# A change to a kernel

A Trainium2 kernel in raw Bass. Each change is traced through the code before it is run; then its result is given, and at the end why.

## The inputs

From the reference program:

~~~python
kernel_name = 'mk_seq_postln_d1_jaxref_r8_6acab3'
~~~

The reference program's inputs, by name, type and shape:

~~~text
L0_attn_x: float32 [4, 1024, 128]
L0_attn_W1: float32 [128, 128]
L0_attn_b1: float32 [128]
L0_attn_W2: float32 [128, 128]
L0_attn_b2: float32 [128]
L0_attn_W3: float32 [128, 128]
L0_attn_b3: float32 [128]
L0_attn_W4: float32 [128, 128]
L0_attn_b4: float32 [128]
L0_ffn_gate_w: float32 [64, 128]
L0_ffn_gate_bias: float32 [64]
L0_ffn_We_gate: float32 [64, 128, 64]
L0_ffn_We_up: float32 [64, 128, 64]
L0_ffn_We_down: float32 [64, 64, 128]
L0_ffn_Ws_gate: float32 [128, 64]
L0_ffn_Ws_up: float32 [128, 64]
L0_ffn_Ws_down: float32 [64, 128]
~~~

## The kernel

This version passes the check below. Parts that the changes do not touch are left out, as marked.

~~~python
from contextlib import ExitStack
import concourse.bass as bass
from concourse import mybir
F32 = mybir.dt.float32
F32R = mybir.dt.float32r
ALU = mybir.AluOpType
ACT = mybir.ActivationFunctionType
AX = mybir.AxisListType
P = 128
HALF = 512
EPS = 1e-5
ROUTE_SCALE = 2.5
TOP_GROUPS = 4
# ... lines 14 to 20 stand in the diff
    GROUPS = 8
    PER_GROUP = E // GROUPS
    NT = S // P
    NH = S // HALF
    TPH = HALF // P
    PAIRS = E // 2
    QP = PAIRS + 1
    STEPS = QP * NH
    SCALE = float(D) ** -0.5
    assert D == P and NH == 2 and E == 64 and w_pairs.shape[0] == QP and PAIRS % UNROLL == 0
    ctx = ExitStack()
    with ctx:
        def sb(name, shape, dt=F32):
# ... lines 34 to 41 stand in the diff
        bo_row = sb("bo_row", [P, P])
        bv_spread = sb("bv_spread", [P, P])
        b_row = sb("b_row", [P, P])
        gwT = sb("gwT", [P, E])
        gbias = sb("gbias", [P, E])
        minus_half = sb("minus_half", [P, TPH])
        x_tok = sb("x_tok", [P, NT, D])
        xT = sb("xT", [P, S])
# ... lines 50 to 58 left out
        oT = sb("oT", [P, 2, 2 * P])
        x_b = sb("x_b", [P, NT, D])
        x_res = sb("x_res", [P, NT, D])
        x1 = sb("x1", [P, NT, D])
# ... lines 63 to 66 left out
        x1T = sb("x1T", [P, S])
        x1T_hi = sb("x1T_hi", [P, 2, S], F32R)
        x1T_lo = sb("x1T_lo", [P, 2, S], F32R)
        exp_neg = sb("exp_neg", [P, NT, E])
        sig = sb("sig", [P, NT, E])
        biased = sb("biased", [P, NT, GROUPS, PER_GROUP])
        hi4, lo4 = (sb(n, [P, NT, GROUPS, 4]) for n in ("hi4", "lo4"))
# ... lines 74 to 82 stand in the diff
        w_tok = sb("w_tok", [P, NT, E])
        wT = sb("wT", [E, S])
# ... lines 85 to 87 left out
        dn_hi = sb("dn_hi", [P, 2, P], F32R)
        dn_lo = sb("dn_lo", [P, 2, P], F32R)
# ... lines 90 to 93 left out
        hid_hi = sb("hid_hi", [P, 2, HALF], F32R)
        hid_lo = sb("hid_lo", [P, 2, HALF], F32R)
        yT = sb("yT", [P, NH, HALF])
        bn2 = sb("bn2", [P, NT, 6])
        mv2 = sb("mv2", [P, NT, 2])
        var_eps2 = sb("var_eps2", [P, NT])
        rstd2 = sb("rstd2", [P, NT])
        y_out = sb("y_out", [P, NT, D])
        ps = ctx.enter_context(nc.psum_tensor("ps", [P, 8, HALF], F32))
        SCORES = (0, 2)
        TURN = (4, 5)
        PV, PROJ = 6, 7
        GATE, UP, SUM = (0, 1), (2, 3), (6, 7)
        PER, FIRST, sem = {}, {}, {}
# ... lines 108 to 116 stand in the diff
            pv_ps=NT // 2, oT_sb=NT // 2, proj_ps=NT // 2, inv_sb=NT // 2, res_sb=NT, bn_sb=NT, mv_sb=NT, ve_sb=NH, rstd_sb=NH, x1_sb=NT,
            x1T_ps=2, x1T_sb=2, x1T_hi_sb=2, x1T_lo_sb=2, logit_ps=1, exp_sb=1, w_ready=1, wT_ps=2, wT_sb=2,
            gu_hi_sb=QP, gu_lo_sb=QP, dn_hi_sb=QP, dn_lo_sb=QP, gu_ps=STEPS, silu_sb=STEPS, m1_sb=STEPS, m2_sb=STEPS,
            hid_hi_a=QP, hid_hi_d=QP, hid_lo_sb=STEPS, dn_ps=STEPS,
            yT_sb=NH, yt_ps=NH, bn2_sb=NT, mv2_sb=NT, ve2_sb=NH, rstd2_sb=NH,
# ... lines 122 to 130 left out
        def upto(name, b, k):
            return sem[name], b * PER[name] + k + FIRST[name]
        def cols(bank, t):
            return ps[:, bank, t * P:(t + 1) * P]
        def tile(m, t):
            return m[:, t * P:(t + 1) * P]
        def half(m, h):
            return m[:, h * HALF:(h + 1) * HALF]
        def split3(to, lhs, rhs, start=True, stop=True):
            nc.tensor.matmul(to, lhs[0], rhs[0], start=start, stop=False)
            nc.tensor.matmul(to, lhs[0], rhs[1], start=False, stop=False)
# ... lines 142 to 163 stand in the diff
                for k in range(2):
                    row = w_scratch[b, 2 * q - 2 + k, :].rearrange("(o s) -> o s", o=1)
                    sp.dma_start(w_spread[k * F:(k + 1) * F, slot, :], row.to_broadcast([F, S])).then_inc(sem[f"spread_in{slot}"], 16)
# ... lines 167 to 175 left out
            def experts(b):
# ... lines 177 to 185 left out
                refill(b, PAIRS, 0)
                sp.wait_ge(*upto("dn_lo_sb", b, QP))
# ... lines 188 to 194 stand in the diff
                sp.wait_ge(*upto("xb_sb", b, 1))
                hold(sp)
                load_x(b + 1)
                experts(b)
# ... lines 199 to 213 stand in the diff
                    if m == 0 and is_third_or_later(a):
                        pe.wait_ge(*upto("y_sb", a - 1, 0))
                    if m:
                        pe.wait_ge(*upto("oT_sb", a, m))
                    pe.wait_ge(*upto("pT_lo_sb", a, 4 * (m + 1)))
                for t in range(part * TPH, (part + 1) * TPH):
                    mm = split3(ps[:, PV, 0:2 * P], (v_hi[:, t, :], v_lo[:, t, :]),
# ... lines 221 to 232 stand in the diff
                for h in range(NH):
# ... lines 234 to 259 stand in the diff
                        for n in ("q_hi", "q_lo", "k_hi", "k_lo"):
                            pe.wait_ge(*upto(n, a, 2))
                    if j >= 2:
                        pe.wait_ge(*upto("probs_sb", a, j - 1))
                    for h in range(NH):
                        mm = split3(ps[:, SCORES[j % 2] + h, :], (tile(qT_hi, j), tile(qT_lo, j)), (half(kT_hi, h), half(kT_lo, h)))
                    mm.then_inc(sem["score_ps"], 1)
                def turn_probs(j):
                    pe.wait_ge(*upto("probs_sb", a, j + 1))
                    for h in range(NH):
                        if j == 0:
                            pe.wait_ge(*upto("v_lo_sb", a, h + 1))
                        else:
                            pe.wait_ge(*upto("pT_lo_sb", a, 2 * j - 1 + h))
# ... lines 274 to 306 stand in the diff
                    if c == 0:
                        pe.wait_ge(*upto("gu_hi_sb", b, q + 1))
                        pe.wait_ge(*upto("gu_lo_sb", b, q + 1))
                    if not is_first(q):
                        pe.wait_ge(*upto("silu_sb", b, NH * q + c - 1))
# ... lines 312 to 324 stand in the diff
                    else:
                        pe.wait_ge(*upto("y_sb", b, 0))
# ... lines 327 to 329 left out
                def pair(q, k, between=None):
                    for c in range(NH):
                        gate_up(q, (k + 1) % UNROLL, c)
# ... lines 333 to 350 stand in the diff
                    if ahead and k == 1:
                        turn_x1(b + 1, 0)
# ... lines 353 to 358 left out
                for k in range(UNROLL):
                    pair(UNROLL * (bodies - 1) + 1 + k, k)
# ... lines 361 to 386 stand in the diff
                act.wait_ge(*upto("pv_ps", a, m + 1))
                if m >= 2:
                    act.wait_ge(*upto("proj_ps", a, m - 1))
                copy(oT[:, m % 2, :], ps[:, PV, 0:2 * P]).then_inc(sem["oT_sb"], 1)
# ... lines 391 to 397 stand in the diff
                    nc.scalar.activation(half(kT_hi, h), ps[:, SCORES[1] + h, :], ACT.Identity, bias=bias_cols[:, 1:2]).then_inc(sem["k_hi"], 1)
                def values_hi(h):
                    act.wait_ge(*upto("v_ps", a, h + 1))
                    copy(v_hi[:, TPH * h:TPH * (h + 1), :].rearrange("p t d -> p (t d)"), ps[:, TURN[h], :]).then_inc(sem["v_hi_sb"], 1)
# ... lines 402 to 418 left out
                for j in range(NT):
                    if j + 1 < NT:
# ... lines 421 to 431 stand in the diff
                copy(half(x1T, h), ps[:, TURN[h], :]).then_inc(sem["x1T_sb"], 1)
                copy(x1T_hi[:, a % 2, h * HALF:(h + 1) * HALF], ps[:, TURN[h], :]).then_inc(sem["x1T_hi_sb"], 1)
            def exp_logits(a):
                act.wait_ge(*upto("logit_ps", a, 1))
                nc.scalar.activation(exp_neg[:, :, :].rearrange("p t e -> p (t e)"), ps[:, TURN[0], :], ACT.Exp, scale=-1.0).then_inc(sem["exp_sb"], 1)
            def turned_weights(a):
                for h in range(NH):
                    act.wait_ge(*upto("wT_ps", a, h + 1))
                    copy(half(wT, h), ps[0:E, TURN[h], :]).then_inc(sem["wT_sb"], 1)
# ... lines 441 to 445 left out
            def dn_split(b, q, raw, slot):
                if not is_first_two(q):
                    act.wait_ge(*upto("dn_ps", b, NH * (q - 1)))
                copy(dn_hi[:, slot, :], w_raw[:, raw, 2 * P:3 * P]).then_inc(sem["dn_hi_sb"], 1)
            def prepare(b):
# ... lines 451 to 457 stand in the diff
                    if not is_first(q):
                        act.wait_ge(*upto("m1_sb", b, NH * q + c - 1))
                    nc.scalar.activation(act_g[:, c, :], ps[:, GATE[c], :], ACT.Silu).then_inc(sem["silu_sb"], 1)
# ... lines 461 to 465 left out
                def body(i, last=False, beside=False):
                    for k in range(UNROLL):
# ... lines 468 to 476 left out
                        if beside and k == 1:
                            turned_x1(b + 1, 0)
                            turned_x1(b + 1, 1)
                        if beside and k == 2:
# ... lines 481 to 486 stand in the diff
                bodies = PAIRS // UNROLL
                if ahead:
                    body(0, beside=True)
# ... lines 490 to 510 stand in the diff
            def power(to, of):
                return nc.gpsimd.tensor_tensor(to, of, minus_half[:, :], ALU.pow)
# ... lines 513 to 519 stand in the diff
                power(rstd[:, TPH * h:TPH * (h + 1)], var_eps[:, TPH * h:TPH * (h + 1)]).then_inc(sem["rstd_sb"], 1)
            def store_weights(a):
                gp.wait_ge(*upto("wT_sb", a, 2))
# ... lines 523 to 538 left out
            def dn_split(b, q, raw, slot):
                gp.wait_ge(*upto("dn_hi_sb", b, q + 1))
                subtract(dn_lo[:, slot, :], w_raw[:, raw, 2 * P:3 * P], dn_hi[:, slot, :]).then_inc(sem["dn_lo_sb"], 1)
# ... lines 542 to 548 left out
                    subtract(hid_lo[:, c, :], hid[:, c, :], hid_hi[:, c, :]).then_inc(sem["hid_lo_sb"], 1)
# ... lines 550 to 571 left out
            root(0, 0)
# ... lines 573 to 580 stand in the diff
                store(b - 1)
# ... lines 582 to 589 left out
        @block.vector
# ... lines 591 to 603 stand in the diff
                two = slice(2 * m, 2 * m + 2)
                ve.wait_ge(*upto("probs_sb", a, 2 * m + 2))
                v.reciprocal(inv_sum[:, two], row_sum[:, two]).then_inc(sem["inv_sb"], 1)
# ... lines 607 to 612 left out
            def moments(a, h):
# ... lines 614 to 622 left out
                v.tensor_scalar(var_eps[:, quad], mv[:, quad, 1], EPS, None, ALU.add).then_inc(sem["ve_sb"], 1)
            def normalise(a, h):
                ve.wait_ge(*upto("rstd_sb", a, h + 1))
# ... lines 626 to 644 stand in the diff
                    for t in range(TPH):
                        j = TPH * h + t
                        v.tensor_scalar(y_out[:, j, :], cols(SUM[h], t), mv2[:, j, 0:1], rstd2[:, j:j + 1],
                                        ALU.subtract, ALU.mult).then_inc(sem["y_sb"], 1)
# ... lines 649 to 661 stand in the diff
                                    v_hi[:, TPH * h:TPH * (h + 1), :].rearrange("p t d -> p (t d)").bitcast(F32),
                                    ALU.subtract).then_inc(sem["v_lo_sb"], 1)
                def row_max(j):
                    ve.wait_ge(*upto("score_ps", a, j + 1))
                    v.tensor_reduce(neg_max[:, j:j + 1], ps[:, SCORES[j % 2]:SCORES[j % 2] + 2, :].rearrange("p a b -> p (a b)"),
                                    AX.X, ALU.max, negate=True).then_inc(sem["max_sb"], 1)
                def probs_lo(j):
                    m = j // 2
                    at = slice((j % 2) * P, (j % 2 + 1) * P)
                    for h in range(NH):
# ... lines 672 to 692 stand in the diff
                residual(a, 2)
            def turned_x1_lo(a, h):
                ve.wait_ge(*upto("x1T_hi_sb", a, h + 1))
                v.tensor_tensor(x1T_lo[:, a % 2, h * HALF:(h + 1) * HALF], ps[:, TURN[h], :],
                                x1T_hi[:, a % 2, h * HALF:(h + 1) * HALF].bitcast(F32), ALU.subtract).then_inc(sem["x1T_lo_sb"], 1)
            class Chain:
                def __init__(self, start):
                    self.start, self.links = start, 0
                def before(self):
                    ve.wait_ge(sem["routing"], self.start + self.links)
# ... lines 703 to 782 stand in the diff
                    ve.wait_ge(*upto("silu_sb", b, n + 1))
                    if not is_first(q):
                        ve.wait_ge(*upto("m2_sb", b, n - 1))
# ... lines 786 to 794 left out
                    if c == 1:
# ... lines 796 to 798 left out
                        v.tensor_copy(hid_hi[:, 1, :], hid[:, 1, :]).then_inc(sem["hid_hi_d"], 1)
                def pair(i, k):
                    for c in range(NH):
# ... lines 802 to 809 stand in the diff
                hidden(0, 1)
                if not ahead:
                    normalise_y(b - 1)
                if ahead:
# ... lines 814 to 817 left out
                    turned_x1_lo(b + 1, 0)
# ... lines 819 to 851 stand in the diff
def is_second(n):
    return isinstance(n, int) and n == 1
def is_third_or_later(n):
    return not (isinstance(n, int) and n < 2)
def is_first_two(q):
    return isinstance(q, int) and q < 2
def kernel(**inputs):
# ... lines 859 to 863 left out
    B, S, D = x.shape
    E, _, F = a["L0_ffn_We_gate"].shape
# ... lines 866 to 868 left out
    w_pairs = np.concatenate([
        pairs(a["L0_ffn_We_gate"], a["L0_ffn_Ws_gate"], 2),
        pairs(a["L0_ffn_We_up"], a["L0_ffn_Ws_up"], 2),
        pairs(a["L0_ffn_We_down"], a["L0_ffn_Ws_down"], 1),
    ], axis=2)
    arrays = {
# ... lines 875 to 877 left out
        "gate_wT": np.ascontiguousarray(a["L0_ffn_gate_w"].T),
# ... lines 879 to 885 stand in the diff
    args.append(nc.dram_tensor("w_scratch", (B, E, S), F32, kind="Internal").ap())
# ... lines 887 to 890 left out
~~~

## The check

Each version is built for the chip and then run in the instruction-level simulator with its race detector on. The run must end, and the outputs must be finite and agree with the reference within bounds. A version can fail by a data race, a semaphore race, a deadlock, NaN or inf, wrong values, a read of memory that it has not written, or a refusal by the build. The simulator fills memory that was never written with NaN and refuses most reads of bytes that still belong to an earlier tile.

## Change 1, to the kernel above

~~~diff
--- before.py
+++ after.py
@@ -14,7 +14,7 @@
 FAR = 1e30
 GONE = -3e38
 UNROLL = 4
-def block_kernel(nc, x, w_qkvo, b_qkvo, gate_wT, gate_bias, w_pairs, ident_in, lower_in, w_scratch, out):
+def block_kernel(nc, x, w_qkvo, b_qkvo, gate_wT, gate_bias, w_pairs, ident_in, w_scratch, out):
     B, S, D = x.shape
     E = gate_wT.shape[1]
     F = P // 2
@@ -34,8 +34,8 @@
             return ctx.enter_context(nc.sbuf_tensor(name, shape, dt))
         ident = sb("ident", [P, P])
         identr = sb("identr", [P, P], F32R)
-        lower = sb("lower", [P, GROUPS, GROUPS])
-        wq, wk, wv, wo = (sb(n, [P, P]) for n in ("wq", "wk", "wv", "wo"))
+        w_att = sb("w_att", [P, 4, P])
+        wq, wk, wv, wo = (w_att[:, i, :] for i in range(4))
         wq_s = sb("wq_s", [P, P])
         bq_s = sb("bq_s", [P, 1])
         bias_cols = sb("bias_cols", [P, 4])
@@ -74,9 +74,10 @@
         hi2, lo2, mn2, mx2 = (sb(n, [P, NT, GROUPS, 2]) for n in ("hi2", "lo2", "mn2", "mx2"))
         hi1, lo1, mn1, mx1 = (sb(n, [P, NT, GROUPS, 1]) for n in ("hi1", "lo1", "mn1", "mx1"))
         g_score = sb("g_score", [P, NT, GROUPS])
-        beats, ties = (sb(n, [P, NT, GROUPS, GROUPS]) for n in ("beats", "ties"))
-        rank, g_in, g_out = (sb(n, [P, NT, GROUPS]) for n in ("rank", "g_in", "g_out"))
-        kept, masked = (sb(n, [P, NT, GROUPS, PER_GROUP]) for n in ("kept", "masked"))
+        g_top = sb("g_top", [P, NT, 8])
+        picked = sb("picked", [P, NT, 8])
+        g_left, g_in, g_cap = (sb(n, [P, NT, GROUPS]) for n in ("g_left", "g_in", "g_cap"))
+        masked = sb("masked", [P, NT, GROUPS, PER_GROUP])
         top8 = sb("top8", [P, NT, 8])
         replaced, chosen, w_raw8 = (sb(n, [P, NT, E]) for n in ("replaced", "chosen", "w_raw8"))
         w_sum, w_den, w_inv, w_scale = (sb(n, [P, NT]) for n in ("w_sum", "w_den", "w_inv", "w_scale"))
@@ -108,9 +109,10 @@
         def signal(name, per, first=0):
             PER[name], FIRST[name] = per, first
             sem[name] = ctx.enter_context(nc.semaphore(name))
-        for name in ("const_in", "const_dve", "brow_ps", "brow_sb"):
+        for name in ("ident_in", "w_att_in", "const_in", "const_dve", "brow_ps", "brow_sb"):
             signal(name, 0)
-        signal("x_in", 16)
+        for h in range(NH):
+            signal(f"x_in{h}", 16)
         for name, per in dict(
             xT_ps=2, xT_a=1, xT_d=1, q_ps=2, k_ps=2, v_ps=2, q_hi=2, k_hi=2, v_hi_sb=2, q_lo=2, k_lo=2, v_lo_sb=2, xb_sb=1,
             score_ps=NT, max_sb=NT, probs_sb=NT, pT_ps=2 * NT, pT_hi_sb=2 * NT, pT_lo_sb=2 * NT,
@@ -142,22 +144,23 @@
             return nc.tensor.matmul(to, lhs[1], rhs[0], start=False, stop=stop)
         def hold(engine):
             engine.sem_inc(sem["held"], 1)
-        PARTS = 20
-        SIGMOID, CHOICE = 3, 26 + 2 * NT
-        signal("routing", SIGMOID + CHOICE)
+        PARTS, LINKS = 17, 27 + 4 * NT
+        signal("routing", LINKS)
         block = ctx.enter_context(nc.Block())
-        N_CONST = 10
+        N_CONST = 3
         @block.sync
         def _(sp):
-            for dst, src in ((ident, ident_in), (wq, w_qkvo[0]), (wk, w_qkvo[1]), (wv, w_qkvo[2]), (wo, w_qkvo[3]), (gwT, gate_wT)):
-                sp.dma_start(dst[:, :], src).then_inc(sem["const_in"], 16)
+            def load_x(a):
+                for h in range(NH):
+                    sp.dma_start(x_tok[:, TPH * h:TPH * (h + 1), :], x[a, h * HALF:(h + 1) * HALF, :].rearrange("(t p) d -> p t d", p=P)).then_inc(sem[f"x_in{h}"], 16)
+            sp.dma_start(ident[:, :], ident_in).then_inc(sem["ident_in"], 16)
+            load_x(0)
+            sp.dma_start(w_att[:, :, :], w_qkvo.rearrange("n a b -> a n b")).then_inc(sem["w_att_in"], 16)
             with nc.allow_non_contiguous_dma(reason="four short bias columns"):
-                sp.dma_start(bias_cols[:, :], b_qkvo.rearrange("n d -> d n")).then_inc(sem["const_in"], 16)
-            sp.dma_start(lower[:, :, :].rearrange("p a b -> p (a b)"), lower_in.to_broadcast([P, GROUPS * GROUPS])).then_inc(sem["const_in"], 16)
+                sp.dma_start(bias_cols[:, :], b_qkvo.rearrange("n d -> d n")).then_inc(sem["w_att_in"], 16)
+            sp.dma_start(bo_row[:, :], b_qkvo[3:4, :].to_broadcast([P, D])).then_inc(sem["const_in"], 16)
+            sp.dma_start(gwT[:, :], gate_wT).then_inc(sem["const_in"], 16)
             sp.dma_start(gbias[:, :], gate_bias.to_broadcast([P, E])).then_inc(sem["const_in"], 16)
-            sp.dma_start(bo_row[:, :], b_qkvo[3:4, :].to_broadcast([P, D])).then_inc(sem["const_in"], 16)
-            def load_x(a):
-                sp.dma_start(x_tok[:, :, :], x[a, :, :].rearrange("(t p) d -> p t d", p=P)).then_inc(sem["x_in"], 16)
             def load_pair(q, slot):
                 sp.dma_start(w_raw[:, slot, :], w_pairs[q, :, :]).then_inc(sem[f"w_in{slot}"], 16)
             def load_spread(b, q, slot):
@@ -188,7 +191,6 @@
                 hold(sp)
                 sp.wait_ge(*upto("m2_sb", b, STEPS))
                 hold(sp)
-            load_x(0)
             with sp.Fori(0, B - 1) as b:
                 sp.wait_ge(*upto("xT_ps", b, 2))
                 hold(sp)
@@ -199,15 +201,13 @@
             experts(B - 1)
         @block.tensor
         def _(pe):
-            pe.wait_ge(sem["const_in"], 16 * N_CONST)
-            pe.wait_ge(sem["const_dve"], 4)
-            nc.tensor.matmul(cols(PROJ, 0), bv_spread[:, :], wo[:, :], start=True, stop=True).then_inc(sem["brow_ps"], 1)
+            pe.wait_ge(sem["ident_in"], 16)
             def project(a, m):
                 pe.wait_ge(*upto("oT_sb", a, m + 1))
                 if m:
                     pe.wait_ge(*upto("res_sb", a, 2 * m))
                 for t in range(2):
-                    mm = nc.tensor.matmul(cols(PROJ, t), oT[:, m % 2, t * P:(t + 1) * P], wo[:, :], start=True, stop=True)
+                    mm = nc.tensor.matmul(cols(PROJ, t), oT[:, m % 2, t * P:(t + 1) * P], wo, start=True, stop=True)
                 mm.then_inc(sem["proj_ps"], 1)
             def mix(a, m, part):
                 if part == 0:
@@ -221,12 +221,20 @@
                                 (pT_hi[:, m % 2, t, :], pT_lo[:, m % 2, t, :]), start=(t == 0), stop=(t == NT - 1))
                 if part == 1:
                     mm.then_inc(sem["pv_ps"], 1)
-            def turn_y(b):
-                for c in range(NH):
-                    pe.wait_ge(*upto("yT_sb", b, c + 1))
-                    for t in range(TPH):
-                        mm = nc.tensor.transpose(cols(SUM[c], t), yT[:, c, t * P:(t + 1) * P], ident[:, :])
-                    mm.then_inc(sem["yt_ps"], 1)
+            def down(b, q, slot, c, stop=False):
+                if c == 0:
+                    pe.wait_ge(*upto("dn_hi_sb", b, q + 1))
+                    pe.wait_ge(*upto("dn_lo_sb", b, q + 1))
+                pe.wait_ge(*upto("hid_lo_sb", b, NH * q + c + 1))
+                split3(ps[:, SUM[c], :], (dn_hi[:, slot, :], dn_lo[:, slot, :]), (hid_hi[:, c, :], hid_lo[:, c, :]),
+                       start=False, stop=stop).then_inc(sem["dn_ps"], 1)
+            def last_down(b, c):
+                down(b, PAIRS, PAIRS % 2, c, stop=True)
+            def turn_y(b, c):
+                pe.wait_ge(*upto("yT_sb", b, c + 1))
+                for t in range(TPH):
+                    mm = nc.tensor.transpose(cols(SUM[c], t), yT[:, c, t * P:(t + 1) * P], ident[:, :])
+                mm.then_inc(sem["yt_ps"], 1)
             def turn_weights(a):
                 pe.wait_ge(*upto("w_ready", a, 1))
                 hold(pe)
@@ -234,26 +242,46 @@
                     for t in range(TPH):
                         mm = nc.tensor.transpose(ps[0:E, TURN[h], t * P:(t + 1) * P], w_tok[:, TPH * h + t, :], ident[:, :])
                     mm.then_inc(sem["wT_ps"], 1)
+            def turn_x1(a, h):
+                pe.wait_ge(*upto("x1_sb", a, TPH * (h + 1)))
+                for t in range(TPH):
+                    mm = nc.tensor.transpose(cols(TURN[h], t), x1[:, TPH * h + t, :], ident[:, :])
+                mm.then_inc(sem["x1T_ps"], 1)
+            def logits(a):
+                pe.wait_ge(*upto("x1T_sb", a, NH))
+                pe.wait_ge(*upto("x1T_lo_sb", a, NH))
+                for j in range(NT):
+                    mm = nc.tensor.matmul(ps[:, TURN[0], j * E:(j + 1) * E], tile(x1T, j), gwT[:, :], start=True, stop=True)
+                mm.then_inc(sem["logit_ps"], 1)
             def attention(a):
-                pe.wait_ge(*upto("x_in", a, 16))
                 if is_second(a):
-                    pe.wait_ge(*upto("exp_sb", 0, 1))
+                    pe.wait_ge(*upto("pT_lo_sb", 0, 2 * NT))
                 elif not is_first(a):
                     pe.wait_ge(*upto("wT_sb", a - 1, 2))
                 for h in range(NH):
+                    pe.wait_ge(*upto(f"x_in{h}", a, 16))
                     for t in range(TPH):
                         mm = nc.tensor.transpose(cols(TURN[h], t), x_tok[:, TPH * h + t, :], ident[:, :])
                     mm.then_inc(sem["xT_ps"], 1)
-                if is_third_or_later(a):
-                    turn_y(a - 2)
-                for h in range(NH):
+                if is_first(a):
+                    pe.wait_ge(sem["const_dve"], 5)
+                if is_second(a):
+                    mix(0, NT // 2 - 1, 0)
+                    mix(0, NT // 2 - 1, 1)
+                for h in range(NH):
+                    if is_third_or_later(a):
+                        last_down(a - 2, h)
                     pe.wait_ge(*upto(("xT_a", "xT_d")[h], a, 1))
                     nc.tensor.matmul(ps[:, SCORES[0] + h, :], wq_s[:, :], half(xT, h), start=True, stop=True).then_inc(sem["q_ps"], 1)
-                    nc.tensor.matmul(ps[:, SCORES[1] + h, :], wk[:, :], half(xT, h), start=True, stop=True).then_inc(sem["k_ps"], 1)
+                    nc.tensor.matmul(ps[:, SCORES[1] + h, :], wk, half(xT, h), start=True, stop=True).then_inc(sem["k_ps"], 1)
+                    if is_second(a) and h == 0:
+                        project(0, NT // 2 - 1)
+                    if is_third_or_later(a) and h == 1:
+                        turn_y(a - 2, 0)
                 def values():
                     for h in range(NH):
                         for t in range(TPH):
-                            mm = nc.tensor.matmul(cols(TURN[h], t), tile(xT, TPH * h + t), wv[:, :], start=True, stop=True)
+                            mm = nc.tensor.matmul(cols(TURN[h], t), tile(xT, TPH * h + t), wv, start=True, stop=True)
                         mm.then_inc(sem["v_ps"], 1)
                 def scores(j):
                     if j == 0:
@@ -274,33 +302,29 @@
                         for t in range(TPH):
                             mm = nc.tensor.transpose(cols(TURN[h], t), probs[:, j % 2, (TPH * h + t) * P:(TPH * h + t + 1) * P], ident[:, :])
                         mm.then_inc(sem["pT_ps"], 1)
+                values()
+                if is_third_or_later(a):
+                    turn_y(a - 2, 1)
                 scores(0)
-                values()
                 scores(1)
+                if is_first(a):
+                    nc.tensor.matmul(cols(PROJ, 0), bv_spread[:, :], wo, start=True, stop=True).then_inc(sem["brow_ps"], 1)
                 for j in range(NT):
                     if j + 2 < NT:
                         scores(j + 2)
-                    if is_second(a) and j == NT - 1:
-                        pe.wait_ge(*upto("pT_lo_sb", a, 2 * j))
-                        turn_weights(0)
-                        pe.wait_ge(*upto("wT_sb", 0, 2))
+                    if is_second(a) and j == 2:
+                        logits(0)
+                        pe.wait_ge(*upto("exp_sb", 0, 1))
                     turn_probs(j)
+                    if is_second(a) and j == 1:
+                        for h in range(NH):
+                            pe.wait_ge(*upto("pT_lo_sb", a, 2 * j + h + 1))
+                            turn_x1(0, h)
                     if j >= 2:
                         mix(a, j // 2 - 1, j % 2)
                     if j >= 4 and j % 2 == 0:
                         project(a, j // 2 - 2)
                 project(a, NT // 2 - 2)
-            def turn_x1(a, h):
-                pe.wait_ge(*upto("x1_sb", a, TPH * (h + 1)))
-                for t in range(TPH):
-                    mm = nc.tensor.transpose(cols(TURN[h], t), x1[:, TPH * h + t, :], ident[:, :])
-                mm.then_inc(sem["x1T_ps"], 1)
-            def logits(a):
-                pe.wait_ge(*upto("x1T_sb", a, NH))
-                pe.wait_ge(*upto("x1T_lo_sb", a, NH))
-                for j in range(NT):
-                    mm = nc.tensor.matmul(ps[:, TURN[0], j * E:(j + 1) * E], tile(x1T, j), gwT[:, :], start=True, stop=True)
-                mm.then_inc(sem["logit_ps"], 1)
             def experts(b, ahead):
                 xs = [(x1T_hi[:, b % 2, c * HALF:(c + 1) * HALF], x1T_lo[:, b % 2, c * HALF:(c + 1) * HALF]) for c in range(NH)]
                 def gate_up(q, slot, c):
@@ -312,13 +336,6 @@
                         pe.wait_ge(*upto("m1_sb", b, NH * q + c - 1))
                     split3(ps[:, GATE[c], :], (gu_hi[:, slot, 0:P], gu_lo[:, slot, 0:P]), xs[c])
                     split3(ps[:, UP[c], :], (gu_hi[:, slot, P:2 * P], gu_lo[:, slot, P:2 * P]), xs[c]).then_inc(sem["gu_ps"], 1)
-                def down(q, slot, c, stop=False):
-                    if c == 0:
-                        pe.wait_ge(*upto("dn_hi_sb", b, q + 1))
-                        pe.wait_ge(*upto("dn_lo_sb", b, q + 1))
-                    pe.wait_ge(*upto("hid_lo_sb", b, NH * q + c + 1))
-                    split3(ps[:, SUM[c], :], (dn_hi[:, slot, :], dn_lo[:, slot, :]), (hid_hi[:, c, :], hid_lo[:, c, :]),
-                           start=False, stop=stop).then_inc(sem["dn_ps"], 1)
                 def seed():
                     if ahead:
                         pe.wait_ge(*upto("res_sb", b + 1, NT))
@@ -333,18 +350,24 @@
                     if between:
                         between()
                     for c in range(NH):
-                        down(q - 1, k % 2, c)
+                        down(b, q - 1, k % 2, c)
                 pe.wait_ge(*upto("x1T_hi_sb", b, NH))
                 pe.wait_ge(*upto("x1T_lo_sb", b, NH))
-                gate_up(0, 0, 0)
                 if ahead:
+                    gate_up(0, 0, 0)
+                    if is_first(b):
+                        pe.wait_ge(*upto("pT_lo_sb", 1, 2 * NT))
+                        turn_weights(0)
                     mix(b + 1, NT // 2 - 1, 0)
                     mix(b + 1, NT // 2 - 1, 1)
+                    gate_up(0, 0, 1)
+                    project(b + 1, NT // 2 - 1)
                 else:
-                    turn_y(b - 1)
-                gate_up(0, 0, 1)
-                if ahead:
-                    project(b + 1, NT // 2 - 1)
+                    for c in range(NH):
+                        last_down(b - 1, c)
+                        gate_up(0, 0, c)
+                    for c in range(NH):
+                        turn_y(b - 1, c)
                 bodies = PAIRS // UNROLL
                 for k in range(UNROLL):
                     pair(1 + k, k, between=seed if k == 0 else None)
@@ -361,26 +384,21 @@
                     if ahead and k == 0:
                         pe.wait_ge(*upto("exp_sb", b + 1, 1))
                         turn_weights(b + 1)
-                for c in range(NH):
-                    down(PAIRS, PAIRS % 2, c, stop=True)
             attention(0)
-            mix(0, NT // 2 - 1, 0)
-            mix(0, NT // 2 - 1, 1)
-            project(0, NT // 2 - 1)
-            turn_x1(0, 0)
-            turn_x1(0, 1)
-            logits(0)
             attention(1)
             experts(0, ahead=True)
             with pe.Fori(1, B - 1) as b:
                 attention(b + 1)
                 experts(b, ahead=True)
             experts(B - 1, ahead=False)
-            turn_y(B - 1)
+            for c in range(NH):
+                last_down(B - 1, c)
+            for c in range(NH):
+                turn_y(B - 1, c)
         @block.scalar
         def _(act):
-            act.wait_ge(sem["const_in"], 16 * N_CONST)
-            act.wait_ge(sem["const_dve"], 4)
+            act.wait_ge(sem["w_att_in"], 32)
+            act.wait_ge(sem["const_dve"], 5)
             def copy(to, of):
                 return nc.scalar.activation(to, of, ACT.Copy)
             def out_turned(a, m):
@@ -391,7 +409,11 @@
             def attention(a, prepare=None):
                 act.wait_ge(*upto("xT_ps", a, 1))
                 copy(half(xT, 0), ps[:, TURN[0], :]).then_inc(sem["xT_a"], 1)
-                for h in range(NH):
+                if is_second(a):
+                    out_turned(0, NT // 2 - 1)
+                for h in range(NH):
+                    if is_third_or_later(a):
+                        summed(a - 2, h)
                     act.wait_ge(*upto("q_ps", a, h + 1))
                     nc.scalar.activation(half(qT_hi, h), ps[:, SCORES[0] + h, :], ACT.Identity, bias=bq_s[:, 0:1]).then_inc(sem["q_hi"], 1)
                     act.wait_ge(*upto("k_ps", a, h + 1))
@@ -421,11 +443,15 @@
                         exps(j + 1)
                     if j >= 4 and j % 2 == 0:
                         out_turned(a, j // 2 - 2)
-                    if is_second(a) and j == NT - 1:
-                        turned_weights(0)
+                    if is_second(a) and j == 2:
+                        exp_logits(0)
                     probs_hi(j)
+                    if is_second(a) and j == 1:
+                        turned_x1(0, 0)
+                        turned_x1(0, 1)
                     if j == 2 and prepare:
                         prepare()
+                        dn_split(a - 1, 0, 0, 0)
                 out_turned(a, NT // 2 - 2)
             def turned_x1(a, h):
                 act.wait_ge(*upto("x1T_ps", a, h + 1))
@@ -451,7 +477,9 @@
                 gu_split(b, 0, 0, 1)
                 gu_split(b, 1, 1, 1)
                 gu_split(b, 2, 2, 1)
-                dn_split(b, 0, 0, 0)
+            def summed(b, c):
+                act.wait_ge(*upto("dn_ps", b, STEPS - 1 + c))
+                copy(yT[:, c, :], ps[:, SUM[c], :]).then_inc(sem["yT_sb"], 1)
             def experts(b, ahead):
                 def silu(q, c):
                     act.wait_ge(*upto("gu_ps", b, NH * q + c + 1))
@@ -481,6 +509,8 @@
                             exp_logits(b + 1)
                 silu(0, 0)
                 if ahead:
+                    if is_first(b):
+                        turned_weights(0)
                     out_turned(b + 1, NT // 2 - 1)
                 silu(0, 1)
                 hid_split(0)
@@ -490,21 +520,19 @@
                 with act.Fori(1 if ahead else 0, bodies - 1) as i:
                     body(i)
                 body(bodies - 1, last=True)
-                for c in range(NH):
-                    act.wait_ge(*upto("dn_ps", b, STEPS - 1 + c))
-                    copy(yT[:, c, :], ps[:, SUM[c], :]).then_inc(sem["yT_sb"], 1)
             attention(0)
-            out_turned(0, NT // 2 - 1)
-            for h in range(NH):
-                turned_x1(0, h)
-            exp_logits(0)
             attention(1, prepare=lambda: prepare(0))
             experts(0, ahead=True)
             with act.Fori(1, B - 1) as b:
                 attention(b + 1, prepare=lambda: prepare(b))
                 experts(b, ahead=True)
             prepare(B - 1)
+            for c in range(NH):
+                summed(B - 2, c)
+            dn_split(B - 1, 0, 0, 0)
             experts(B - 1, ahead=False)
+            for c in range(NH):
+                summed(B - 1, c)
         @block.gpsimd
         def _(gp):
             gp.wait_ge(sem["brow_sb"], 1)
@@ -513,7 +541,8 @@
             def subtract(to, a, hi):
                 return nc.gpsimd.tensor_tensor(to, a, hi.bitcast(F32), ALU.subtract)
             def x_and_bias(a):
-                gp.wait_ge(*upto("x_in", a, 16))
+                for h in range(NH):
+                    gp.wait_ge(*upto(f"x_in{h}", a, 16))
                 nc.gpsimd.tensor_tensor(x_b[:, :, :], x_tok[:, :, :], b_row[:, :].unsqueeze(1).to_broadcast([P, NT, D]), ALU.add).then_inc(sem["xb_sb"], 1)
             def root(a, h):
                 gp.wait_ge(*upto("ve_sb", a, h + 1))
@@ -573,8 +602,8 @@
             root(0, 1)
             x_and_bias(1)
             prepare(0)
+            root(1, 0)
             store_weights(0)
-            root(1, 0)
             experts(0, ahead=True)
             with gp.Fori(1, B - 1) as b:
                 finish(b - 1)
@@ -591,13 +620,13 @@
         def _(ve):
             v = nc.vector
             v.memset(minus_half[:, :], -0.5).then_inc(sem["y_sb"], 1)
-            ve.wait_ge(sem["const_in"], 16 * N_CONST)
+            v.memset(picked[:, :, :], GONE).then_inc(sem["const_dve"], 1)
+            ve.wait_ge(sem["ident_in"], 16)
+            v.tensor_copy(identr[:, :], ident[:, :]).then_inc(sem["const_dve"], 1)
+            ve.wait_ge(sem["w_att_in"], 32)
+            v.tensor_scalar(wq_s[:, :], wq, SCALE, None, ALU.mult).then_inc(sem["const_dve"], 1)
+            v.tensor_scalar(bq_s[:, :], bias_cols[:, 0:1], SCALE, None, ALU.mult).then_inc(sem["const_dve"], 1)
             v.tensor_copy(bv_spread[:, :], bias_cols[:, 2:3].to_broadcast([P, P])).then_inc(sem["const_dve"], 1)
-            v.tensor_copy(identr[:, :], ident[:, :]).then_inc(sem["const_dve"], 1)
-            v.tensor_scalar(wq_s[:, :], wq[:, :], SCALE, None, ALU.mult).then_inc(sem["const_dve"], 1)
-            v.tensor_scalar(bq_s[:, :], bias_cols[:, 0:1], SCALE, None, ALU.mult).then_inc(sem["const_dve"], 1)
-            ve.wait_ge(sem["brow_ps"], 1)
-            v.tensor_tensor(b_row[:, :], cols(PROJ, 0), bo_row[:, :], ALU.add).then_inc(sem["brow_sb"], 1)
             def rest(to, of, bias, hi):
                 return v.scalar_tensor_tensor(out=to, in0=of, scalar=bias, in1=hi.bitcast(F32), op0=ALU.add, op1=ALU.subtract)
             def residual(a, m):
@@ -626,19 +655,18 @@
                 for j in range(TPH * h, TPH * (h + 1)):
                     v.tensor_scalar(x1[:, j, :], x_res[:, j, :], mv[:, j, 0:1], rstd[:, j:j + 1],
                                     ALU.subtract, ALU.mult).then_inc(sem["x1_sb"], 1)
-            def moments_y(b):
-                for h in range(NH):
-                    quad = slice(TPH * h, TPH * (h + 1))
-                    ve.wait_ge(*upto("yt_ps", b, h + 1))
-                    for t in range(TPH):
-                        v.bn_stats(bn2[:, TPH * h + t, :], cols(SUM[h], t)).then_inc(sem["bn2_sb"], 1)
-                    for t in range(TPH):
-                        j = TPH * h + t
-                        ve.wait_ge(*upto("bn2_sb", b, j + 1))
-                        hold(ve)
-                        v.bn_aggr(mv2[:, j, :], bn2[:, j, :]).then_inc(sem["mv2_sb"], 1)
-                    ve.wait_ge(*upto("mv2_sb", b, TPH * (h + 1)))
-                    v.tensor_scalar(var_eps2[:, quad], mv2[:, quad, 1], EPS, None, ALU.add).then_inc(sem["ve2_sb"], 1)
+            def moments_y(b, h):
+                quad = slice(TPH * h, TPH * (h + 1))
+                ve.wait_ge(*upto("yt_ps", b, h + 1))
+                for t in range(TPH):
+                    v.bn_stats(bn2[:, TPH * h + t, :], cols(SUM[h], t)).then_inc(sem["bn2_sb"], 1)
+                for t in range(TPH):
+                    j = TPH * h + t
+                    ve.wait_ge(*upto("bn2_sb", b, j + 1))
+                    hold(ve)
+                    v.bn_aggr(mv2[:, j, :], bn2[:, j, :]).then_inc(sem["mv2_sb"], 1)
+                ve.wait_ge(*upto("mv2_sb", b, TPH * (h + 1)))
+                v.tensor_scalar(var_eps2[:, quad], mv2[:, quad, 1], EPS, None, ALU.add).then_inc(sem["ve2_sb"], 1)
             def normalise_y(b):
                 for h in range(NH):
                     ve.wait_ge(*upto("rstd2_sb", b, h + 1))
@@ -649,13 +677,20 @@
             def attention(a):
                 ve.wait_ge(*upto("xT_ps", a, 2))
                 v.tensor_copy(half(xT, 1), ps[:, TURN[1], :]).then_inc(sem["xT_d"], 1)
-                if is_third_or_later(a):
-                    moments_y(a - 2)
+                if is_second(a):
+                    normalise(0, 0)
                 for h in range(NH):
                     ve.wait_ge(*upto("q_hi", a, h + 1))
                     rest(half(qT_lo, h), ps[:, SCORES[0] + h, :], bq_s[:, 0:1], half(qT_hi, h)).then_inc(sem["q_lo"], 1)
                     ve.wait_ge(*upto("k_hi", a, h + 1))
                     rest(half(kT_lo, h), ps[:, SCORES[1] + h, :], bias_cols[:, 1:2], half(kT_hi, h)).then_inc(sem["k_lo"], 1)
+                    if is_second(a) and h == 0:
+                        residual(0, NT // 2 - 1)
+                        moments(0, 1)
+                    if is_third_or_later(a) and h == 1:
+                        moments_y(a - 2, 0)
+                if is_second(a):
+                    normalise(0, 1)
                 def values_lo(h):
                     ve.wait_ge(*upto("v_hi_sb", a, h + 1))
                     v.tensor_tensor(v_lo[:, TPH * h:TPH * (h + 1), :].rearrange("p t d -> p (t d)"), ps[:, TURN[h], :],
@@ -672,21 +707,30 @@
                         ve.wait_ge(*upto("pT_hi_sb", a, 2 * j + h + 1))
                         v.tensor_tensor(pT_lo[:, m % 2, TPH * h:TPH * (h + 1), at], ps[:, TURN[h], :].rearrange("p (t d) -> p t d", d=P),
                                         pT_hi[:, m % 2, TPH * h:TPH * (h + 1), at].bitcast(F32), ALU.subtract).then_inc(sem["pT_lo_sb"], 1)
+                row_max(0)
+                for h in range(NH):
+                    values_lo(h)
+                if is_third_or_later(a):
+                    moments_y(a - 2, 1)
+                row_max(1)
                 if is_third_or_later(a):
                     normalise_y(a - 2)
-                row_max(0)
-                for h in range(NH):
-                    values_lo(h)
-                row_max(1)
+                if is_first(a):
+                    ve.wait_ge(sem["const_in"], 16 * N_CONST)
+                    ve.wait_ge(sem["brow_ps"], 1)
+                    v.tensor_tensor(b_row[:, :], cols(PROJ, 0), bo_row[:, :], ALU.add).then_inc(sem["brow_sb"], 1)
                 if is_second(a):
-                    routing = Chain(SIGMOID)
+                    routing = Chain(0)
                 for j in range(NT):
                     if j + 2 < NT:
                         row_max(j + 2)
                     probs_lo(j)
                     if is_second(a):
-                        for part in range(3 * j, min(3 * j + 3, PARTS)):
-                            choose(part, routing)
+                        if j == 1:
+                            turned_x1_lo(0, 0)
+                            turned_x1_lo(0, 1)
+                        for part in range(4 * (j - 2), min(4 * (j - 1), PARTS)) if j >= 2 else ():
+                            choose(a, part, routing)
                     if j >= 5 and j % 2 == 1:
                         residual(a, (j - 5) // 2)
                 moments(a, 0)
@@ -703,80 +747,75 @@
                 def link(self, instruction):
                     instruction.then_inc(sem["routing"], 1)
                     self.links += 1
-            def choose(part, chain):
+            def choose(a, part, chain):
                 def flat(m):
                     return m[:, :, :, :].rearrange("p t g e -> p (t g) e")
-                groups = [P, NT, GROUPS, GROUPS]
-                members = [P, NT * GROUPS, PER_GROUP]
-                other = g_score[:, :, :].unsqueeze(2).to_broadcast(groups)
-                own = g_score[:, :, :].unsqueeze(3).to_broadcast(groups)
                 scored = masked[:, :, :, :].rearrange("p t g e -> p t (g e)")
                 step = chain.link
-                chain.before()
                 if part == 0:
+                    ve.wait_ge(*upto("exp_sb", a, 1))
+                else:
+                    chain.before()
+                if part == 0:
+                    step(v.tensor_scalar(exp_neg[:, :, :], exp_neg[:, :, :], 1.0, None, ALU.add))
+                    chain.before()
+                if part < 4:
+                    quarter = slice(part * NT // 4, (part + 1) * NT // 4)
+                    step(v.reciprocal(sig[:, quarter, :], exp_neg[:, quarter, :]))
+                elif part == 4:
+                    step(v.tensor_tensor(biased[:, :, :, :].rearrange("p t g e -> p t (g e)"), sig[:, :, :],
+                                         gbias[:, :].unsqueeze(1).to_broadcast([P, NT, E]), ALU.add))
+                elif part == 5:
                     step(v.tensor_tensor(flat(hi4), flat(biased)[:, :, 0:4], flat(biased)[:, :, 4:8], ALU.max))
                     step(v.tensor_tensor(flat(lo4), flat(biased)[:, :, 0:4], flat(biased)[:, :, 4:8], ALU.min))
-                elif part in (1, 3):
-                    hi_a, hi_b, mn, w = ((hi4, hi2, mn2, 2), (hi2, hi1, mn1, 1))[part == 3]
+                elif part in (6, 7):
+                    hi_a, lo_a, hi_b, lo_b, mn, mx, w = ((hi4, lo4, hi2, lo2, mn2, mx2, 2), (hi2, lo2, hi1, lo1, mn1, mx1, 1))[part - 6]
+                    step(v.tensor_tensor(flat(mn), flat(hi_a)[:, :, 0:w], flat(hi_a)[:, :, w:2 * w], ALU.min))
+                    step(v.tensor_tensor(flat(mx), flat(lo_a)[:, :, 0:w], flat(lo_a)[:, :, w:2 * w], ALU.max))
                     step(v.tensor_tensor(flat(hi_b), flat(hi_a)[:, :, 0:w], flat(hi_a)[:, :, w:2 * w], ALU.max))
-                    step(v.tensor_tensor(flat(mn), flat(hi_a)[:, :, 0:w], flat(hi_a)[:, :, w:2 * w], ALU.min))
-                elif part in (2, 4):
-                    lo_a, lo_b, mn, mx, w = ((lo4, lo2, mn2, mx2, 2), (lo2, lo1, mn1, mx1, 1))[part == 4]
-                    step(v.tensor_tensor(flat(mx), flat(lo_a)[:, :, 0:w], flat(lo_a)[:, :, w:2 * w], ALU.max))
                     chain.before()
                     step(v.tensor_tensor(flat(lo_b), flat(mn), flat(mx), ALU.max))
-                elif part == 5:
+                elif part == 8:
                     step(v.tensor_tensor(g_score[:, :, :], hi1[:, :, :, 0], lo1[:, :, :, 0], ALU.add))
                     chain.before()
-                    step(v.tensor_tensor(beats[:, :, :, :], other, own, ALU.is_gt))
-                elif part == 6:
-                    step(v.tensor_tensor(ties[:, :, :, :], other, own, ALU.is_equal))
-                elif part == 7:
-                    step(v.tensor_tensor(ties[:, :, :, :], ties[:, :, :, :], lower[:, :, :].unsqueeze(1).to_broadcast(groups), ALU.mult))
-                elif part == 8:
-                    step(v.tensor_tensor(beats[:, :, :, :], beats[:, :, :, :], ties[:, :, :, :], ALU.add))
+                    hold(ve)
+                    for t in range(NT):
+                        step(v.max(g_top[:, t, :], g_score[:, t, :]))
+                    chain.before()
+                    step(v.tensor_copy(picked[:, :, 0:TOP_GROUPS], g_top[:, :, 0:TOP_GROUPS]))
                 elif part == 9:
-                    step(v.tensor_reduce(rank[:, :, :], beats[:, :, :, :], AX.X, ALU.add))
+                    hold(ve)
+                    for t in range(NT):
+                        step(v.match_replace(out=g_left[:, t, :], in_to_replace=picked[:, t, :], in_values=g_score[:, t, :], imm_value=GONE))
+                    chain.before()
+                    step(v.tensor_tensor(g_in[:, :, :], g_left[:, :, :], g_score[:, :, :], ALU.not_equal))
+                    chain.before()
+                    step(v.tensor_scalar(g_cap[:, :, :], g_in[:, :, :], 2 * FAR, -FAR, ALU.mult, ALU.add))
                 elif part == 10:
-                    step(v.tensor_scalar(g_in[:, :, :], rank[:, :, :], TOP_GROUPS - 0.5, None, ALU.is_lt))
-                    chain.before()
-                    step(v.tensor_scalar(g_out[:, :, :], g_in[:, :, :], FAR, -FAR, ALU.mult, ALU.add))
+                    step(v.tensor_tensor(flat(masked), flat(biased), g_cap[:, :, :].rearrange("p t g -> p (t g)").unsqueeze(2).to_broadcast([P, NT * GROUPS, PER_GROUP]), ALU.min))
                 elif part == 11:
-                    step(v.tensor_tensor(flat(kept), flat(biased), g_in[:, :, :].rearrange("p t g -> p (t g)").unsqueeze(2).to_broadcast(members), ALU.mult))
-                elif part == 12:
-                    step(v.tensor_tensor(flat(masked), flat(kept), g_out[:, :, :].rearrange("p t g -> p (t g)").unsqueeze(2).to_broadcast(members), ALU.add))
-                elif part == 13:
                     hold(ve)
                     for t in range(NT):
                         step(v.max(top8[:, t, :], scored[:, t, :]))
-                elif part == 14:
+                elif part == 12:
                     hold(ve)
                     for t in range(NT):
                         step(v.match_replace(out=replaced[:, t, :], in_to_replace=top8[:, t, :], in_values=scored[:, t, :], imm_value=GONE))
+                elif part == 13:
+                    step(v.tensor_tensor(chosen[:, :, :], replaced[:, :, :], scored, ALU.not_equal))
+                elif part == 14:
+                    step(v.tensor_tensor(w_raw8[:, :, :], sig[:, :, :], chosen[:, :, :], ALU.mult))
                 elif part == 15:
-                    step(v.tensor_tensor(chosen[:, :, :], replaced[:, :, :], scored, ALU.not_equal))
-                elif part == 16:
-                    step(v.tensor_tensor(w_raw8[:, :, :], sig[:, :, :], chosen[:, :, :], ALU.mult))
-                elif part == 17:
                     step(v.tensor_reduce(w_sum[:, :], w_raw8[:, :, :], AX.X, ALU.add))
                     chain.before()
                     step(v.tensor_scalar(w_den[:, :], w_sum[:, :], 1e-20, None, ALU.add))
-                elif part == 18:
+                    chain.before()
                     step(v.reciprocal(w_inv[:, :], w_den[:, :]))
                     chain.before()
                     step(v.tensor_scalar(w_scale[:, :], w_inv[:, :], ROUTE_SCALE, None, ALU.mult))
-                elif part == 19:
+                elif part == 16:
                     v.tensor_tensor(w_tok[:, :, :], w_raw8[:, :, :], w_scale[:, :].unsqueeze(2).to_broadcast([P, NT, E]),
                                     ALU.mult).then_inc(sem["w_ready"], 1)
-            def sigmoid(a):
-                chain = Chain(a * PER["routing"])
-                ve.wait_ge(*upto("exp_sb", a, 1))
-                chain.link(v.tensor_scalar(exp_neg[:, :, :], exp_neg[:, :, :], 1.0, None, ALU.add))
-                chain.before()
-                chain.link(v.reciprocal(sig[:, :, :], exp_neg[:, :, :]))
-                chain.before()
-                chain.link(v.tensor_tensor(biased[:, :, :, :].rearrange("p t g e -> p t (g e)"), sig[:, :, :],
-                                           gbias[:, :].unsqueeze(1).to_broadcast([P, NT, E]), ALU.add))
             def experts(b, ahead):
                 def hidden(q, c, spread=None, loads=None):
                     n = NH * q + c
@@ -802,8 +841,10 @@
                         hidden(UNROLL * i + 1 + k, c, (k + 1) % UNROLL, i + 1)
                 bodies = PAIRS // UNROLL
                 if not ahead:
-                    moments_y(b - 1)
+                    moments_y(b - 1, 0)
                 hidden(0, 0)
+                if not ahead:
+                    moments_y(b - 1, 1)
                 if ahead:
                     normalise(b + 1, 0)
                     residual(b + 1, NT // 2 - 1)
@@ -819,33 +860,27 @@
                     turned_x1_lo(b + 1, 1)
                     pair(0, 2)
                     pair(0, 3)
-                    sigmoid(b + 1)
-                    routing = Chain((b + 1) * PER["routing"] + SIGMOID)
-                    for part in range(PARTS):
-                        pair(1 + part // UNROLL, part % UNROLL)
-                        choose(part, routing)
-                    assert routing.links == CHOICE and PARTS % UNROLL == 0
-                    rest_of = 1 + PARTS // UNROLL
+                    routing = Chain((b + 1) * LINKS)
+                    rest_of = 1 - (-PARTS // UNROLL)
+                    for n in range(UNROLL * (rest_of - 1)):
+                        pair(1 + n // UNROLL, n % UNROLL)
+                        if n < PARTS:
+                            choose(b + 1, n, routing)
+                    assert routing.links == LINKS
                 else:
                     rest_of = 0
                 with ve.Fori(rest_of, bodies) as i:
                     for k in range(UNROLL):
                         pair(i, k)
             attention(0)
-            normalise(0, 0)
-            residual(0, NT // 2 - 1)
-            moments(0, 1)
-            normalise(0, 1)
-            for h in range(NH):
-                turned_x1_lo(0, h)
-            sigmoid(0)
             attention(1)
             experts(0, ahead=True)
             with ve.Fori(1, B - 1) as b:
                 attention(b + 1)
                 experts(b, ahead=True)
             experts(B - 1, ahead=False)
-            moments_y(B - 1)
+            for h in range(NH):
+                moments_y(B - 1, h)
             normalise_y(B - 1)
 def is_first(n):
     return isinstance(n, int) and n == 0
@@ -879,7 +914,6 @@
         "gate_bias": a["L0_ffn_gate_bias"][None],
         "w_pairs": np.ascontiguousarray(w_pairs),
         "ident_in": np.eye(P, dtype=np.float32),
-        "lower_in": np.tril(np.ones((8, 8), np.float32), -1).reshape(1, -1),
     }
     nc = bacc.Bacc("TRN2", target_bir_lowering=False, num_devices=1)
     args = [nc.dram_tensor(n, v.shape, mybir.dt.from_np(v.dtype), kind="ExternalInput").ap() for n, v in arrays.items()]
~~~

### Trace

1. Hunks in order.
 - The `lower_in` argument and `lower` tile go. `w_att` [P,4,P] replaces four weight tiles, with `wq..wo` as its slices.
 - Ranking tiles become `g_top`, `picked`, `g_left`, `g_in`, `g_cap`.
 - Semaphores: `ident_in` and `w_att_in` are new; `x_in` splits into `x_in0`/`x_in1`. `PARTS` is 17, `LINKS` is 27+4*NT, `N_CONST` is 3.
 - sync: loads are reordered and x comes in two halves.
 - tensor: `down`, `last_down`, `turn_y`, `turn_x1` and `logits` are moved. In `attention(1)` the tail of batch 0 (mix, project, turn_x1, logits) is interleaved; `turn_weights(0)` moves to `experts(0)`. Banks touched are TURN 4,5, PV 6, PROJ 7, SUM 6,7 and SCORES 0 to 3.
 - scalar: `summed`, `out_turned(0,3)`, `turned_x1(0,..)`, `exp_logits(0)` and `dn_split` move.
 - gpsimd: two x waits; `root(1,0)` goes before `store_weights(0)`.
 - vector: constants reordered, `moments_y` split by half, `choose(a, part, chain)` absorbs `sigmoid`, and batch 0's routing runs inside `attention(1)`.

2. Sizes. `NH == 2` with HALF 512 gives S = 1024, so NT = 8 and TPH = 4. PAIRS is 32, QP 33, STEPS 66. `bodies` is 8.

3. Does `const_dve` reach 5? The increments are the `picked` memset, `identr`, `wq_s`, `bq_s` and `bv_spread`: five. `w_att_in` receives two DMAs, 32, and both the vector and scalar engines wait for 32. `const_in` receives `bo_row`, `gwT` and `gbias`: 48 = 16 * 3. Each waits for the full total, which the Trainium skill's DMA page says is the point where the data has landed.

4. Who reads `gwT` and `gbias`, and after what? The vector engine waits on `const_in` in `attention(0)` before its `b_row` add. `gbias` is read by part 4 of `choose` later on that engine. `gwT` is read by `logits(0)` on the tensor engine, which waits for `x1T_lo_sb`, produced by the vector engine after that wait. Closed.

5. Does `project(0, 0)` overwrite bank 7 while `b_row` is still read? It waits `oT_sb` >= 1, which follows `pv_ps`, which follows `mix(0,0,..)` with its wait on `pT_lo_sb` >= 4. Those increments come from `probs_lo`, issued by the vector engine after the `b_row` add. ScalarE and VectorE are strict FIFO queues in the Trainium skill's PSUM page, so the read precedes. Closed.

6. Routing links per batch: part 0 gives 2 (5 after parts 1 to 3), part 4 gives 6, part 5 gives 8, parts 6 and 7 give 16, part 8 adds 1+8+1 for 26, part 9 adds 8+1+1 for 36, part 10 gives 37, parts 11 and 12 give 53, parts 13 and 14 give 55, part 15 gives 59. `LINKS` = 27 + 32 = 59. It agrees. In `experts`, `-PARTS // UNROLL` is -5, so `rest_of` is 6, n runs 0 to 19, and `Fori(6, 8)` does the rest. Part counts agree.

7. Which parts run in `attention(1)`? `range(4 * (j - 2), min(4 * (j - 1), PARTS)) if j >= 2`: j=2 runs 0 to 3, j=3 runs 4 to 7, j=4 runs 8 to 11, j=5 runs 12 to 15, j=6 runs 16, j=7 none. `Chain(0)` makes these links 1 to 59, so this is the routing of batch 0.

8. What does part 0 wait for there? The call is `choose(a, part, routing)` under `if is_second(a)`, so a = 1. Part 0 then executes `ve.wait_ge(*upto("exp_sb", a, 1))`. `upto` returns `b * PER[name] + k + FIRST[name]`, and `exp_sb=1` gives 1*1 + 1 = 2, plus the offset FIRST. The signal loop's end is left out, but the offset shifts every waiter alike: the tensor engine's `upto("exp_sb", 0, 1)` is one lower. With the default offset of 0 the vector engine waits for 2.

9. How many `exp_sb` increments can have occurred? Only `exp_logits` increments it, once a call. In `attention(1)` the scalar engine calls `exp_logits(0)` at j == 2, the first increment. The next is `exp_logits(b + 1)` in `experts(0, ahead=True)` under `beside and k == 2`, after `attention(1)` on the same queue. So can the scalar engine leave `attention(1)` while the vector engine is held?

10. Vector order at j=2: `row_max(4)`, `probs_lo(2)`, then part 0's wait. `row_max(5)`, at j=3, comes after it. So `max_sb` for this attention stops at 5 of 8. On the tensor engine `scores(6)` waits for `probs_sb` 5 of this batch and may pass, but `scores(7)` needs `probs_sb` 6, the exponentials of tile 5. Those use `neg_max[:, 5]`, never written; the wait inside `exps` is on a left-out line. Independently of it, `probs_lo(3)` lies behind the held wait too, so `pT_lo_sb` stops at 6 for this batch. `turn_probs(4)` waits `upto("pT_lo_sb", a, 2 * j - 1 + h)`, 7 with j=4, h=0, so the tensor engine stops there in `attention(1)`.

11. Consequence: the tensor engine never reaches `experts(0)`, so `logits(1)`, which must precede the second `logit_ps`, is never issued. `exp_logits(1)` waits `upto("logit_ps", 1, 1)` = 2, and `logit_ps` has only the increment of `logits(0)`. `exp_sb` therefore stays at 1. `logits(1)` also needs `x1` of batch 1, from `normalise(1, ..)`, behind the vector engine's own wait. The cycle is closed on every schedule.

12. Does anything stop the kernel before that? `attention(1)` start: transposes wait for `pT_lo_sb` 16, so TURN is free. `project(0,3)` follows `out_turned(0,3)`, which the scalar engine issues right after the `xT_a` copy, before the q reads. The vector engine's `residual(0,3)` comes after the h=0 q and k remainders, and its projection was issued after h=0's matmuls: no cycle. `turn_x1(0,h)` waits for `pT_lo_sb` of j=1, so bank 4+h has been read; `logits(0)` waits for `x1T_lo_sb`, and `turn_probs(2)` for `exp_sb` 1. Those close.

13. New operands: `picked` columns 4 to 7 are set to GONE by the memset; `v.max` over 8 group scores yields 8 values; all tiles lie in SBUF. Nothing visible is refused, and the removed `lower` has no remaining printed reader.

14. Weighing: the constants, banks and link counts hold, and the ranking would select properly. The batch index given to `choose` in `attention(1)` names batch 1 while the exponentials ready there are batch 0's. The vector engine waits for an increment that depends on its own later work. The forecast is a hang in the second attention, certain on every schedule.

Verdict before the run: it deadlocks (chance of passing: 3 in 100).

### Result

The version deadlocked.

~~~text
DeadlockException: Deadlock detected!
simulate(): machine quiescent with 34 timeline(s) still parked — deadlock:
  core 0 I-3163: parked on SemWait { wait: SyncWait { sync_type: semaphore, id: 122, ant_name: Some("max_sb"), wait_mode: sem_ge_imm, wait_value: Some(14), wait_reg: None }, receive_overhead_ns: 4 }
  core 0 I-4195: parked on SemWait { wait: SyncWait { sync_type: semaphore, id: 134, ant_name: Some("ve_sb"), wait_mode: sem_ge_imm, wait_value: Some(3), wait_reg: None }, receive_overhead_ns: 35 }
  core 0 I-4793: parked on SemWait { wait: SyncWait { sync_type: semaphore, id: 142, ant_name: Some("exp_sb"), wait_mode: sem_ge_imm, wait_value: Some(2), wait_reg: None }, receive_overhead_ns: 7 }
[cut]
~~~

## Trying a fix

Steps 8 to 11 found this fault: the vector engine is parked at `exp_sb` >= 2, because `choose(a, part, routing)` in `attention(1)` names batch 1 while routing batch 0. `max_sb` >= 14 is tile 5 of batch 1, behind that wait. The call has to name batch 0.

~~~diff
--- before.py
+++ after.py
@@ -731,5 +731,5 @@
                             turned_x1_lo(0, 1)
                         for part in range(4 * (j - 2), min(4 * (j - 1), PARTS)) if j >= 2 else ():
-                            choose(a, part, routing)
+                            choose(a - 1, part, routing)
                     if j >= 5 and j % 2 == 1:
                         residual(a, (j - 5) // 2)
~~~

With `a - 1` part 0 waits for `exp_sb` 1, which `exp_logits(0)` gives at j == 2 of `attention(1)` before the scalar engine needs later row maxima. `a` is used nowhere else in `choose`, and the link values from `Chain(0)` stay. The remaining risk is a second fault behind the hang: a race in the reordered PSUM turns, the group selection, or the last expert stage. Steps 3 to 6 and 12 speak against most of it. Chance of passing: 77 in 100.

The patched version passed the check.

The run confirms that naming batch 0 removes the hang and that no second fault hid behind it in the simulator; the patched version was not run on a chip. The patch cures the fault: under `is_second(a)`, `a - 1` is 0. It adds no order beyond the wait that the routing needs and gives up nothing of the change. In `experts`, `choose(b + 1, n, routing)` already names its own batch, so no other printed call needs mending.

## Why change 1 failed

The rule comes from the code: a wait on an in-order engine cannot be met by an increment that depends on that engine's later work. In the kernel before the change, `sigmoid(0)` waited for batch 0's exponentials and ran before `attention(1)`. A chip would hang too (not run); the hang page of the Trainium skill lists unsatisfiable semaphore waits as a cause.

The trace in hindsight. Step 8 decided it, by evaluating `upto("exp_sb", 1, 1)` as 2; steps 9 to 11 closed the cycle.

One clause of step 10 is false: `neg_max[:, 5]` was written before, by `row_max(5)` in `attention(0)`, since the column index does not depend on the batch; only batch 1's value is missing. The verdict does not rest on that clause. The link count of 59, the five `const_dve` increments, the five row maxima and `pT_lo_sb` stopping at 6 of this batch all recount.

Step 8 took the offset as 0 because the end of the signal loop is left out; the printed value 2 supports it. Step 10 left open the wait inside `exps`; the message shows that some engine waits for row 5's maximum, likely there.

The pass of the patched version shows that the lines checked in steps 3 to 6 and 12 hide no other failure in the simulator.

To carry over. When one batch's work is moved inside another batch's loop and its wait is moved into a shared helper, evaluate the helper's semaphore target with the batch index actually passed, and check that the increment does not depend on later work of the waiting engine.
